# A change to a kernel

A Trainium2 kernel in raw Bass. Each change is traced through the code before it is run; then its result is given, and at the end why.

## The inputs

From the reference program:

~~~python
kernel_name = 'mk_rec_standalone_d1_rec_r8_21c91a'
~~~

The reference program's inputs, by name, type and shape:

~~~text
r_dense: float32 [512, 13]
r_sparse_idx: int32 [512, 26]
L0_rec_emb_tables: float32 [26, 12500, 64]
L0_rec_dw1: float32 [13, 64]
L0_rec_db1: float32 [64]
L0_rec_dw2: float32 [64, 64]
L0_rec_db2: float32 [64]
L0_rec_ow1: float32 [2079, 512]
L0_rec_ob1: float32 [512]
L0_rec_ow2: float32 [512, 256]
L0_rec_ob2: float32 [256]
L0_rec_ow3: float32 [256, 128]
L0_rec_ob3: float32 [128]
L0_rec_ow4: float32 [128, 1]
L0_rec_ob4: float32 [1]
~~~

## The kernel

This version passes the check below.

~~~python
from contextlib import ExitStack
import concourse.bass as bass
from concourse import mybir
B = 512
NF = 26
V = 12500
D = 64
ND = 13
NE = NF + 1
H1, H2, H3 = 512, 256, 128
P = 128
TILES = B // P
FIELD_CHUNKS = NF // 2
QUAD = 32
QUAD_COLS = [(1, 7), (7, 13), (13, 20), (20, 27)]
SLOTS = 7
ONES_ROW = NE
CHUNKS = FIELD_CHUNKS + SLOTS
W_GROUP = 4
W_GROUPS = CHUNKS // W_GROUP
W_RING = 3
FREE_AT = {0: 4, 8: 8, 16: 12, 24: 13}
HALF = P // 2
GRPS = HALF // 4
DENSE_X, DENSE_W1, DENSE_W2, DENSE_B1, DENSE_B2 = 0, B, B + D, B + 2 * D, B + 2 * D + 1
DENSE_COLS = B + 2 * D + 2
IDENT, OW2, OW3 = 0, P, P + 4 * H2
OW4 = OW3 + 2 * H3
OB2, OB3, OB4 = OW4 + 1, OW4 + 3, OW4 + 4
SMALL_COLS = OW4 + 5
F32 = mybir.dt.float32
F32R = mybir.dt.float32r
I32 = mybir.dt.int32
ACT = mybir.ActivationFunctionType
ALU = mybir.AluOpType
def build(nc, idx, tables, dense_pack, small_pack, w1, out):
    with ExitStack() as ctx:
        def sb(name, shape, dt=F32):
            return ctx.enter_context(nc.sbuf_tensor(name, shape, dt))
        def ps(name, shape):
            return ctx.enter_context(nc.psum_tensor(name, shape, F32))
        def sem(name):
            return ctx.enter_context(nc.semaphore(name))
        idx_raw = sb("idx_raw", [P, TILES, NF], I32)
        idx_wrap = sb("idx_wrap", [P, TILES, NF], I32)
        idx_pos = sb("idx_pos", [P, TILES, NF], I32)
        idx_lim = sb("idx_lim", [P, TILES, NF], I32)
        table_base = sb("table_base", [P, TILES, NF], I32)
        rows = sb("rows", [P, TILES, NF], I32)
        tile_rows = sb("tile_rows", [P, 2, NF], I32)
        gathered = sb("gathered", [P, NF, D])
        dense_sb = sb("dense_sb", [D, DENSE_COLS])
        small = sb("small", [P, SMALL_COLS])
        dense_h = sb("dense_h", [D, B])
        dense_emb = sb("dense_emb", [D, B])
        w_raw = sb("w_raw", [P, W_RING, W_GROUP, H1])
        w_hi = sb("w_hi", [P, CHUNKS, H1], F32R)
        w_lo = sb("w_lo", [P, CHUNKS, H1], F32R)
        emb = sb("emb", [P, NE, P])
        x_hi = sb("x_hi", [P, FIELD_CHUNKS, P], F32R)
        x_lo = sb("x_lo", [P, FIELD_CHUNKS, P], F32R)
        pairs = sb("pairs", [P, SLOTS, P])
        p_hi = sb("p_hi", [P, SLOTS, P], F32R)
        p_lo = sb("p_lo", [P, SLOTS, P], F32R)
        z1 = sb("z1", [P, H1])
        z1t = sb("z1t", [P, H1 // P, P])
        z2t = sb("z2t", [P, H2 // P, P])
        z3t = sb("z3t", [P, P])
        y = sb("y", [1, B])
        ident = small[:, IDENT:IDENT + P]
        ow2 = small[:, OW2:OW2 + 4 * H2].rearrange("p (k n) -> p k n", k=4)
        ow3 = small[:, OW3:OW3 + 2 * H3].rearrange("p (k n) -> p k n", k=2)
        ow4 = small[:, OW4:OW4 + 1]
        turned = [ps(f"turned{i}", [P, 4 * P]) for i in range(2)]
        acc = ps("acc", [P, H1])
        inter = [ps(f"inter{i}", [P, 512]) for i in range(2)]
        bank_a, bank_b, bank_c = (ps(f"bank_{x}", [P, 512]) for x in "abc")
        dense_mm1, dense_mm2 = bank_a[0:D, :], bank_b[0:D, :]
        z1_turned = [bank_a[:, 0:2 * P], bank_b[:, 0:2 * P]]
        z2_ps = [bank_c[:, 0:P], bank_a[:, 0:P]]
        z3_ps = bank_b[:, 0:P]
        y_ps = bank_c[0:1, 0:P]
        idx_in = sem("idx_in")
        base_made = sem("base_made")
        idx_step = sem("idx_step")
        rows_ready = sem("rows_ready")
        rows_copied = sem("rows_copied")
        dense_in = sem("dense_in")
        small_in = sem("small_in")
        w_in = [sem(f"w_in{i}") for i in range(W_RING)]
        w_hi_done = sem("w_hi_done")
        w_lo_done = sem("w_lo_done")
        dense_mm = sem("dense_mm")
        dense_act = sem("dense_act")
        ones_set = sem("ones_set")
        chunk_in = [sem(f"chunk_in{c}") for c in range(FIELD_CHUNKS)]
        chunk_free = sem("chunk_free")
        hi_done = sem("hi_done")
        raw_done = sem("raw_done")
        pool_went_on = sem("pool_went_on")
        pe_went_on = sem("pe_went_on")
        lo_done = sem("lo_done")
        dense_placed = sem("dense_placed")
        inter_done = sem("inter_done")
        moved_act = sem("moved_act")
        moved_dve = sem("moved_dve")
        p_hi_done = sem("p_hi_done")
        p_lo_done = sem("p_lo_done")
        acc_done = sem("acc_done")
        z1_done = sem("z1_done")
        z1_turn = sem("z1_turn")
        z1t_done = sem("z1t_done")
        z2_mm = sem("z2_mm")
        z2_act = sem("z2_act")
        z2_dve = sem("z2_dve")
        z3_mm = sem("z3_mm")
        z3_act = sem("z3_act")
        y_mm = sem("y_mm")
        y_done = sem("y_done")
        y_out = sem("y_out")
        block = ctx.enter_context(nc.Block())
        def moved(k, j, q):
            lo, hi = QUAD_COLS[q]
            src = inter[k][QUAD * j:QUAD * j + NE, 0:GRPS * NF].rearrange("p (n g) -> p n g", g=NF)
            dst = pairs[QUAD * q:QUAD * q + NE, 0:hi - lo, HALF * k:HALF * (k + 1)]
            return src[:, :, lo - 1:hi - 1], dst.rearrange("p s (n j) -> p n s j", j=4)[:, :, :, j]
        SPLIT_SLOTS = [(0, 4), (4, SLOTS)]
        @block.sync
        def _(sp):
            sp.dma_start(idx_raw[:], idx).then_inc(idx_in, 16)
            for g in range(W_GROUPS):
                if g >= W_RING:
                    sp.wait_ge(w_lo_done, g - W_RING + 1)
                sp.dma_start(w_raw[:, g % W_RING], w1[:, g * W_GROUP:(g + 1) * W_GROUP, :]) \
                  .then_inc(w_in[g % W_RING], 16)
            sp.wait_ge(y_done, TILES)
            sp.dma_start(out, y[:]).then_inc(y_out, 16)
            sp.wait_ge(y_out, 16)
        @block.gpsimd
        def _(pool):
            nc.gpsimd.iota(table_base[:], pattern=[[0, TILES], [V, NF]], base=0,
                           channel_multiplier=0).then_inc(base_made, 1)
            pool.wait_ge(rows_ready, 1)
            with pool.Fori(0, TILES // 2) as pair:
                for half in range(2):
                    t = pair * 2 + half
                    nc.gpsimd.tensor_copy(tile_rows[:, half, :], rows[:, bass.ds(t, 1), :]) \
                      .then_inc(rows_copied, 1)
                    pool.wait_ge(rows_copied, t + 1)
                    for s in range(NF):
                        c = s // 2
                        if s in FREE_AT:
                            pool.wait_ge(chunk_free, t * FIELD_CHUNKS + FREE_AT[s])
                            pool.sem_inc(pool_went_on, 1)
                        pool.indirect_dma_start(
                            out=gathered[:, s, :], out_offset=None, in_=tables,
                            in_offset=bass.IndirectOffsetOnAxis(ap=tile_rows[:, half, s:s + 1], axis=0),
                        ).then_inc(chunk_in[c], 16)
        @block.tensor
        def _(pe):
            pe.sem_inc(chunk_free, FIELD_CHUNKS)
            pe.wait_ge(dense_in, 16)
            nc.tensor.matmul(dense_mm1, dense_sb[0:ND, DENSE_W1:DENSE_W1 + D],
                             dense_sb[0:ND, DENSE_X:DENSE_X + B], start=True, stop=True).then_inc(dense_mm, 1)
            pe.wait_ge(dense_act, 1)
            nc.tensor.matmul(dense_mm2, dense_sb[:, DENSE_W2:DENSE_W2 + D],
                             dense_h[:], start=True, stop=True).then_inc(dense_mm, 1)
            pe.wait_ge(small_in, 16)
            def product(hi, lo, chunk, first=False, last=False):
                nc.tensor.matmul(acc[:], hi, w_hi[:, chunk, :], start=first, stop=False)
                nc.tensor.matmul(acc[:], hi, w_lo[:, chunk, :], start=False, stop=False)
                return nc.tensor.matmul(acc[:], lo, w_hi[:, chunk, :], start=False, stop=last)
            with pe.Fori(0, TILES) as t:
                def field_product(c):
                    if c % W_GROUP == 0:
                        pe.wait_ge(w_lo_done, c // W_GROUP + 1)
                    pe.wait_ge(lo_done, t * FIELD_CHUNKS + c + 1)
                    product(x_hi[:, c, :], x_lo[:, c, :], c, first=(c == 0))
                for c in range(FIELD_CHUNKS):
                    bank = turned[c % 2]
                    pe.wait_ge(chunk_in[c], t * 32 + 32)
                    if c >= 2:
                        pe.wait_ge(raw_done, t * NF + 2 * (c - 1))
                    nc.tensor.transpose(bank[:, 0:P], gathered[:, 2 * c:2 * c + 2, :]
                                        .rearrange("p f d -> p (f d)"), ident)
                    nc.tensor.transpose(bank[0:D, P:2 * P], gathered[:, 2 * c + 1, :], ident) \
                      .then_inc(chunk_free, 1)
                    if c:
                        field_product(c - 1)
                field_product(FIELD_CHUNKS - 1)
                pe.wait_ge(raw_done, (t + 1) * NF)
                pe.wait_ge(dense_placed, t + 1)
                pe.sem_inc(pe_went_on, 1)
                for b in range(P):
                    k, j, n = b // HALF, b % 4, b % HALF // 4
                    mm = nc.tensor.matmul(inter[k][QUAD * j:QUAD * j + NE, n * NF:(n + 1) * NF],
                                          emb[0:D, :, b], emb[0:D, 1:NE, b], start=True, stop=True)
                    if b % HALF == HALF - 1:
                        mm.then_inc(inter_done, 1)
                for n, (lo, hi) in enumerate(SPLIT_SLOTS):
                    pe.wait_ge(p_lo_done, t * 2 + n + 1)
                    if n == 0:
                        pe.wait_ge(w_lo_done, W_GROUPS)
                    for s in range(lo, hi):
                        mm = product(p_hi[:, s, :], p_lo[:, s, :], FIELD_CHUNKS + s, last=(s == SLOTS - 1))
                mm.then_inc(acc_done, 1)
                for k in range(H1 // P):
                    if k % 2 == 0:
                        pe.wait_ge(z1_done, t * 2 + k // 2 + 1)
                    mm = nc.tensor.transpose(z1_turned[k // 2][:, k % 2 * P:(k % 2 + 1) * P],
                                             z1[:, k * P:(k + 1) * P], ident)
                    if k % 2:
                        mm.then_inc(z1_turn, 1)
                for m in range(H2 // P):
                    for k in range(H1 // P):
                        if m == 0 and k % 2 == 0:
                            pe.wait_ge(z1t_done, t * 2 + k // 2 + 1)
                        mm = nc.tensor.matmul(z2_ps[m], ow2[:, k, m * P:(m + 1) * P],
                                              z1t[:, k, :], start=(k == 0), stop=(k == H1 // P - 1))
                    mm.then_inc(z2_mm, 1)
                pe.wait_ge(z2_act, t + 1)
                nc.tensor.matmul(z3_ps, ow3[:, 0, :], z2t[:, 0, :], start=True, stop=False)
                pe.wait_ge(z2_dve, t + 1)
                nc.tensor.matmul(z3_ps, ow3[:, 1, :], z2t[:, 1, :], start=False, stop=True) \
                  .then_inc(z3_mm, 1)
                pe.wait_ge(z3_act, t + 1)
                nc.tensor.matmul(y_ps, ow4, z3t[:], start=True, stop=True).then_inc(y_mm, 1)
        @block.scalar
        def _(act):
            act.dma_start(dense_sb[:], dense_pack).then_inc(dense_in, 16)
            act.dma_start(small[:], small_pack).then_inc(small_in, 16)
            act.wait_ge(dense_mm, 1)
            nc.scalar.activation(dense_h[:], dense_mm1, ACT.Relu,
                                 bias=dense_sb[:, DENSE_B1:DENSE_B1 + 1]).then_inc(dense_act, 1)
            act.wait_ge(dense_mm, 2)
            nc.scalar.activation(dense_emb[:], dense_mm2, ACT.Relu,
                                 bias=dense_sb[:, DENSE_B2:DENSE_B2 + 1]).then_inc(dense_act, 1)
            for g in range(W_GROUPS):
                act.wait_ge(w_in[g % W_RING], 16 * (g // W_RING + 1))
                nc.scalar.activation(w_hi[:, g * W_GROUP:(g + 1) * W_GROUP, :], w_raw[:, g % W_RING],
                                     ACT.Copy).then_inc(w_hi_done, 1)
            act.wait_ge(small_in, 16)
            with act.Fori(0, TILES) as t:
                for c in range(FIELD_CHUNKS):
                    bank = turned[c % 2]
                    act.wait_ge(chunk_free, t * FIELD_CHUNKS + FIELD_CHUNKS + c + 1)
                    nc.scalar.activation(emb[:, 1 + 2 * c, :], bank[:, 0:P], ACT.Copy).then_inc(raw_done, 1)
                    nc.scalar.activation(emb[0:D, 2 + 2 * c, :], bank[0:D, P:2 * P], ACT.Copy).then_inc(raw_done, 1)
                for k in range(2):
                    act.wait_ge(inter_done, t * 2 + k + 1)
                    for j in range(2):
                        for q in range(4):
                            src, dst = moved(k, j, q)
                            last = nc.scalar.activation(dst, src, ACT.Copy)
                    last.then_inc(moved_act, 1)
                act.wait_ge(moved_act, t * 2 + 2)
                act.wait_ge(moved_dve, t * 2 + 2)
                for lo, hi in SPLIT_SLOTS:
                    nc.scalar.activation(p_hi[:, lo:hi, :], pairs[:, lo:hi, :], ACT.Copy).then_inc(p_hi_done, 1)
                act.wait_ge(acc_done, t + 1)
                for k in range(2):
                    half = slice(k * H1 // 2, (k + 1) * H1 // 2)
                    nc.scalar.activation(z1[:, half], acc[:, half], ACT.Relu).then_inc(z1_done, 1)
                act.wait_ge(z2_mm, t * 2 + 1)
                nc.scalar.activation(z2t[:, 0, :], z2_ps[0], ACT.Relu,
                                     bias=small[:, OB2:OB2 + 1]).then_inc(z2_act, 1)
                act.wait_ge(z3_mm, t + 1)
                nc.scalar.activation(z3t[:], z3_ps, ACT.Relu,
                                     bias=small[:, OB3:OB3 + 1]).then_inc(z3_act, 1)
        @block.vector
        def _(dve):
            dve.wait_ge(idx_in, 16)
            nc.vector.tensor_scalar(idx_wrap[:], idx_raw[:], 0, V, ALU.is_lt, ALU.mult).then_inc(idx_step, 1)
            dve.wait_ge(idx_step, 1)
            nc.vector.tensor_tensor(idx_pos[:], idx_raw[:], idx_wrap[:], ALU.add).then_inc(idx_step, 1)
            dve.wait_ge(idx_step, 2)
            nc.vector.tensor_scalar(idx_lim[:], idx_pos[:], 0, V - 1, ALU.max, ALU.min).then_inc(idx_step, 1)
            dve.wait_ge(idx_step, 3)
            dve.wait_ge(base_made, 1)
            nc.vector.tensor_tensor(rows[:], idx_lim[:], table_base[:], ALU.add).then_inc(rows_ready, 1)
            nc.vector.memset(pairs[:], 1.0).then_inc(ones_set, 1)
            for g in range(W_GROUPS):
                dve.wait_ge(w_hi_done, g + 1)
                part = slice(g * W_GROUP, (g + 1) * W_GROUP)
                nc.vector.tensor_tensor(w_lo[:, part, :], w_raw[:, g % W_RING], w_hi[:, part, :],
                                        ALU.subtract).then_inc(w_lo_done, 1)
            dve.wait_ge(dense_act, 2)
            dve.wait_ge(ones_set, 1)
            dve.wait_ge(small_in, 16)
            with dve.Fori(0, TILES) as t:
                tile = bass.ds(t * P, P)
                nc.vector.tensor_copy(emb[0:D, 0, :], dense_emb[:, tile])
                nc.vector.tensor_copy(pairs[0:D, SLOTS - 1, :], dense_emb[:, tile]).then_inc(dense_placed, 1)
                for c in range(FIELD_CHUNKS):
                    dve.wait_ge(raw_done, t * NF + 2 * c + 1)
                    nc.vector.tensor_copy(x_hi[:, c, :], emb[:, 1 + 2 * c, :]).then_inc(hi_done, 1)
                    dve.wait_ge(hi_done, t * FIELD_CHUNKS + c + 1)
                    nc.vector.tensor_tensor(x_lo[:, c, :], emb[:, 1 + 2 * c, :], x_hi[:, c, :],
                                            ALU.subtract).then_inc(lo_done, 1)
                for k in range(2):
                    dve.wait_ge(inter_done, t * 2 + k + 1)
                    for j in range(2, 4):
                        for q in range(4):
                            src, dst = moved(k, j, q)
                            last = nc.vector.tensor_copy(dst, src)
                    last.then_inc(moved_dve, 1)
                for n, (lo, hi) in enumerate(SPLIT_SLOTS):
                    dve.wait_ge(p_hi_done, t * 2 + n + 1)
                    nc.vector.tensor_tensor(p_lo[:, lo:hi, :], pairs[:, lo:hi, :], p_hi[:, lo:hi, :],
                                            ALU.subtract).then_inc(p_lo_done, 1)
                for k in range(2):
                    dve.wait_ge(z1_turn, t * 2 + k + 1)
                    nc.vector.tensor_copy(z1t[:, 2 * k:2 * k + 2, :],
                                          z1_turned[k].rearrange("p (k b) -> p k b", k=2)).then_inc(z1t_done, 1)
                dve.wait_ge(z2_mm, t * 2 + 2)
                nc.vector.tensor_scalar(z2t[:, 1, :], z2_ps[1], small[:, OB2 + 1:OB2 + 2], 0.0,
                                        ALU.add, ALU.max).then_inc(z2_dve, 1)
                dve.wait_ge(y_mm, t + 1)
                nc.vector.tensor_scalar(y[:, tile], y_ps, small[0:1, OB4:OB4 + 1], None,
                                        ALU.add).then_inc(y_done, 1)
def lay_out(inputs):
    import numpy as np
    def given(name):
        return np.asarray(inputs[name])
    ow1 = given("L0_rec_ow1")
    w1 = np.zeros((P, CHUNKS, H1), ow1.dtype)
    fields = ow1[D:NE * D].reshape(FIELD_CHUNKS, P, H1)
    w1[:, 0:FIELD_CHUNKS] = fields.transpose(1, 0, 2)
    for q, (lo, hi) in enumerate(QUAD_COLS):
        for g in range(lo, hi):
            for f in range(g):
                pair = NE * D + f * NE - f * (f + 1) // 2 + g - f - 1
                w1[QUAD * q + f, FIELD_CHUNKS + g - lo] = ow1[pair]
    w1[0:D, CHUNKS - 1] = ow1[0:D]
    w1[ONES_ROW, FIELD_CHUNKS] = given("L0_rec_ob1")
    dense_pack = np.zeros((D, DENSE_COLS), ow1.dtype)
    dense_pack[0:ND, DENSE_X:DENSE_X + B] = given("r_dense").T
    dense_pack[0:ND, DENSE_W1:DENSE_W1 + D] = given("L0_rec_dw1")
    dense_pack[:, DENSE_W2:DENSE_W2 + D] = given("L0_rec_dw2")
    dense_pack[:, DENSE_B1] = given("L0_rec_db1")
    dense_pack[:, DENSE_B2] = given("L0_rec_db2")
    small = np.zeros((P, SMALL_COLS), ow1.dtype)
    small[:, IDENT:IDENT + P] = np.eye(P, dtype=ow1.dtype)
    small[:, OW2:OW2 + 4 * H2] = given("L0_rec_ow2").reshape(4, P, H2).transpose(1, 0, 2).reshape(P, -1)
    small[:, OW3:OW3 + 2 * H3] = given("L0_rec_ow3").reshape(2, P, H3).transpose(1, 0, 2).reshape(P, -1)
    small[:, OW4:OW4 + 1] = given("L0_rec_ow4")
    small[:, OB2:OB2 + 2] = given("L0_rec_ob2").reshape(2, P).T
    small[:, OB3] = given("L0_rec_ob3")
    small[0, OB4] = given("L0_rec_ob4")[0]
    idx = given("r_sparse_idx").reshape(TILES, P, NF).transpose(1, 0, 2)
    return {
        "idx": np.ascontiguousarray(idx),
        "tables": given("L0_rec_emb_tables").reshape(NF * V, D),
        "dense_pack": dense_pack,
        "small_pack": small,
        "w1": w1,
    }
def kernel(**inputs):
    import concourse.bacc as bacc
    from concourse.bass_utils import run_bass_kernel_spmd
    nc = bacc.Bacc("TRN2", target_bir_lowering=False, num_devices=1)
    arrays = lay_out(inputs)
    args = [nc.dram_tensor(name, a.shape, mybir.dt.from_np(a.dtype), kind="ExternalInput").ap()
            for name, a in arrays.items()]
    out = nc.dram_tensor("out", (1, B), F32, kind="ExternalOutput").ap()
    build(nc, *args, out)
    got = run_bass_kernel_spmd(nc, [arrays], core_ids=[0])
    return got.results[0]["out"].reshape(B, 1)
~~~

## The check

Each version is built for the chip and then run in the instruction-level simulator with its race detector on. The run must end, and the outputs must be finite and agree with the reference within bounds. A version can fail by a data race, a semaphore race, a deadlock, NaN or inf, wrong values, a read of memory that it has not written, or a refusal by the build. The simulator fills memory that was never written with NaN and refuses most reads of bytes that still belong to an earlier tile. The race detector takes semaphore waits and drains, with what follows from them, as order. Queue order serves between TensorE's matmuls and transposes, except in the row-tile case below; on another engine it does not order a compute instruction's write after an earlier compute instruction's read, whatever the distance. It also counts as data races, when nothing orders them, two engines on one PSUM bank and 32-partition quadrant, reads included; two matmuls from different row tiles of one tiling mode into one bank and quadrant; and two Pool instructions in which different Q7 cores both read or both write the same 16 partitions, the cores being counted from each operand's start partition. A wait on an engine's compute instruction covers its earlier compute instructions. Most reads of SBUF or PSUM bytes last written under another tensor's name are refused, padding included.

## Change 1, to the kernel above

~~~diff
--- before.py
+++ after.py
@@ -12,9 +12,16 @@
 TILES = B // P
 FIELD_CHUNKS = NF // 2
 QUAD = 32
-QUAD_COLS = [(1, 7), (7, 13), (13, 20), (20, 27)]
 SLOTS = 7
-ONES_ROW = NE
+EARLY_CHUNKS = 8
+EARLY = 2 * EARLY_CHUNKS // 4
+QUAD_SLOTS = [6, 6, 7, 7]
+PLACES = 4 * SLOTS
+DENSE_PLACE = SLOTS - 1
+IDLE_PLACE = 2 * SLOTS - 1
+SPARSE_PLACES = ([SLOTS * q + s for q in range(4) for s in range(EARLY)]
+                 + [SLOTS * q + s for q in range(4) for s in range(EARLY, QUAD_SLOTS[q])])
+ONES_ROW = PLACES
 CHUNKS = FIELD_CHUNKS + SLOTS
 W_GROUP = 4
 W_GROUPS = CHUNKS // W_GROUP
@@ -22,6 +29,8 @@
 FREE_AT = {0: 4, 8: 8, 16: 12, 24: 13}
 HALF = P // 2
 GRPS = HALF // 4
+AHEAD = 5
+LAST = TILES - 1
 DENSE_X, DENSE_W1, DENSE_W2, DENSE_B1, DENSE_B2 = 0, B, B + D, B + 2 * D, B + 2 * D + 1
 DENSE_COLS = B + 2 * D + 2
 IDENT, OW2, OW3 = 0, P, P + 4 * H2
@@ -56,7 +65,7 @@
         w_raw = sb("w_raw", [P, W_RING, W_GROUP, H1])
         w_hi = sb("w_hi", [P, CHUNKS, H1], F32R)
         w_lo = sb("w_lo", [P, CHUNKS, H1], F32R)
-        emb = sb("emb", [P, NE, P])
+        emb = sb("emb", [P, PLACES, P])
         x_hi = sb("x_hi", [P, FIELD_CHUNKS, P], F32R)
         x_lo = sb("x_lo", [P, FIELD_CHUNKS, P], F32R)
         pairs = sb("pairs", [P, SLOTS, P])
@@ -74,12 +83,12 @@
         turned = [ps(f"turned{i}", [P, 4 * P]) for i in range(2)]
         acc = ps("acc", [P, H1])
         inter = [ps(f"inter{i}", [P, 512]) for i in range(2)]
-        bank_a, bank_b, bank_c = (ps(f"bank_{x}", [P, 512]) for x in "abc")
+        bank_a, bank_b = (ps(f"bank_{x}", [P, 512]) for x in "ab")
         dense_mm1, dense_mm2 = bank_a[0:D, :], bank_b[0:D, :]
         z1_turned = [bank_a[:, 0:2 * P], bank_b[:, 0:2 * P]]
-        z2_ps = [bank_c[:, 0:P], bank_a[:, 0:P]]
-        z3_ps = bank_b[:, 0:P]
-        y_ps = bank_c[0:1, 0:P]
+        z2_ps = [bank_a[:, 0:P], bank_b[:, 0:P]]
+        z3_ps = bank_a[:, 0:P]
+        y_ps = bank_b[0:1, 0:P]
         idx_in = sem("idx_in")
         base_made = sem("base_made")
         idx_step = sem("idx_step")
@@ -119,12 +128,19 @@
         y_done = sem("y_done")
         y_out = sem("y_out")
         block = ctx.enter_context(nc.Block())
-        def moved(k, j, q):
-            lo, hi = QUAD_COLS[q]
-            src = inter[k][QUAD * j:QUAD * j + NE, 0:GRPS * NF].rearrange("p (n g) -> p n g", g=NF)
-            dst = pairs[QUAD * q:QUAD * q + NE, 0:hi - lo, HALF * k:HALF * (k + 1)]
-            return src[:, :, lo - 1:hi - 1], dst.rearrange("p s (n j) -> p n s j", j=4)[:, :, :, j]
-        SPLIT_SLOTS = [(0, 4), (4, SLOTS)]
+        SPLIT_SLOTS = [(0, EARLY), (EARLY, SLOTS)]
+        def place(s):
+            return SPARSE_PLACES[s]
+        def move(copy, k, quads, lo, hi):
+            for j in quads:
+                for q in range(4):
+                    top = min(hi, QUAD_SLOTS[q])
+                    src = inter[k][QUAD * j:QUAD * j + PLACES, 0:GRPS * PLACES] \
+                        .rearrange("p (n g) -> p n g", g=PLACES)[:, :, SLOTS * q + lo:SLOTS * q + top]
+                    dst = pairs[QUAD * q:QUAD * q + PLACES, lo:top, HALF * k:HALF * (k + 1)] \
+                        .rearrange("p s (n j) -> p n s j", j=4)[:, :, :, j]
+                    last = copy(dst, src)
+            return last
         @block.sync
         def _(sp):
             sp.dma_start(idx_raw[:], idx).then_inc(idx_in, 16)
@@ -170,40 +186,42 @@
                 nc.tensor.matmul(acc[:], hi, w_hi[:, chunk, :], start=first, stop=False)
                 nc.tensor.matmul(acc[:], hi, w_lo[:, chunk, :], start=False, stop=False)
                 return nc.tensor.matmul(acc[:], lo, w_hi[:, chunk, :], start=False, stop=last)
-            with pe.Fori(0, TILES) as t:
-                def field_product(c):
-                    if c % W_GROUP == 0:
-                        pe.wait_ge(w_lo_done, c // W_GROUP + 1)
-                    pe.wait_ge(lo_done, t * FIELD_CHUNKS + c + 1)
-                    product(x_hi[:, c, :], x_lo[:, c, :], c, first=(c == 0))
-                for c in range(FIELD_CHUNKS):
-                    bank = turned[c % 2]
-                    pe.wait_ge(chunk_in[c], t * 32 + 32)
-                    if c >= 2:
-                        pe.wait_ge(raw_done, t * NF + 2 * (c - 1))
-                    nc.tensor.transpose(bank[:, 0:P], gathered[:, 2 * c:2 * c + 2, :]
-                                        .rearrange("p f d -> p (f d)"), ident)
-                    nc.tensor.transpose(bank[0:D, P:2 * P], gathered[:, 2 * c + 1, :], ident) \
-                      .then_inc(chunk_free, 1)
-                    if c:
-                        field_product(c - 1)
-                field_product(FIELD_CHUNKS - 1)
-                pe.wait_ge(raw_done, (t + 1) * NF)
+            def turn(t, c):
+                bank = turned[c % 2]
+                pe.wait_ge(chunk_in[c], t * 32 + 32)
+                if c >= 2:
+                    pe.wait_ge(raw_done, t * NF + 2 * (c - 1))
+                nc.tensor.transpose(bank[:, 0:P], gathered[:, 2 * c:2 * c + 2, :]
+                                    .rearrange("p f d -> p (f d)"), ident)
+                nc.tensor.transpose(bank[0:D, P:2 * P], gathered[:, 2 * c + 1, :], ident) \
+                  .then_inc(chunk_free, 1)
+            def field_product(t, c):
+                if c % W_GROUP == 0:
+                    pe.wait_ge(w_lo_done, c // W_GROUP + 1)
+                pe.wait_ge(lo_done, t * FIELD_CHUNKS + c + 1)
+                product(x_hi[:, c, :], x_lo[:, c, :], c, first=(c == 0))
+            def interactions(t, chunks, lo, hi):
+                pe.wait_ge(raw_done, t * NF + 2 * chunks)
                 pe.wait_ge(dense_placed, t + 1)
                 pe.sem_inc(pe_went_on, 1)
                 for b in range(P):
                     k, j, n = b // HALF, b % 4, b % HALF // 4
-                    mm = nc.tensor.matmul(inter[k][QUAD * j:QUAD * j + NE, n * NF:(n + 1) * NF],
-                                          emb[0:D, :, b], emb[0:D, 1:NE, b], start=True, stop=True)
+                    to = inter[k][QUAD * j:QUAD * j + PLACES, n * PLACES:(n + 1) * PLACES]
+                    of = emb[0:D, :, b]
+                    if hi - lo < SLOTS:
+                        to = to.rearrange("p (q s) -> p q s", q=4)[:, :, lo:hi]
+                        of = of.rearrange("p (q s) -> p q s", q=4)[:, :, lo:hi]
+                    mm = nc.tensor.matmul(to, emb[0:D, :, b], of, start=True, stop=True)
                     if b % HALF == HALF - 1:
                         mm.then_inc(inter_done, 1)
-                for n, (lo, hi) in enumerate(SPLIT_SLOTS):
-                    pe.wait_ge(p_lo_done, t * 2 + n + 1)
-                    if n == 0:
-                        pe.wait_ge(w_lo_done, W_GROUPS)
-                    for s in range(lo, hi):
-                        mm = product(p_hi[:, s, :], p_lo[:, s, :], FIELD_CHUNKS + s, last=(s == SLOTS - 1))
-                mm.then_inc(acc_done, 1)
+            def pair_product(t, part):
+                pe.wait_ge(p_lo_done, t * 2 + part + 1)
+                pe.wait_ge(w_lo_done, W_GROUPS)
+                for s in range(*SPLIT_SLOTS[part]):
+                    mm = product(p_hi[:, s, :], p_lo[:, s, :], FIELD_CHUNKS + s, last=(s == SLOTS - 1))
+                if part:
+                    mm.then_inc(acc_done, 1)
+            def z1_to_features(t):
                 for k in range(H1 // P):
                     if k % 2 == 0:
                         pe.wait_ge(z1_done, t * 2 + k // 2 + 1)
@@ -211,6 +229,7 @@
                                              z1[:, k * P:(k + 1) * P], ident)
                     if k % 2:
                         mm.then_inc(z1_turn, 1)
+            def layer2(t):
                 for m in range(H2 // P):
                     for k in range(H1 // P):
                         if m == 0 and k % 2 == 0:
@@ -218,13 +237,62 @@
                         mm = nc.tensor.matmul(z2_ps[m], ow2[:, k, m * P:(m + 1) * P],
                                               z1t[:, k, :], start=(k == 0), stop=(k == H1 // P - 1))
                     mm.then_inc(z2_mm, 1)
+            def layer3(t):
                 pe.wait_ge(z2_act, t + 1)
                 nc.tensor.matmul(z3_ps, ow3[:, 0, :], z2t[:, 0, :], start=True, stop=False)
                 pe.wait_ge(z2_dve, t + 1)
                 nc.tensor.matmul(z3_ps, ow3[:, 1, :], z2t[:, 1, :], start=False, stop=True) \
                   .then_inc(z3_mm, 1)
+            def layer4(t):
                 pe.wait_ge(z3_act, t + 1)
                 nc.tensor.matmul(y_ps, ow4, z3t[:], start=True, stop=True).then_inc(y_mm, 1)
+            for c in range(AHEAD):
+                turn(0, c)
+                if c:
+                    field_product(0, c - 1)
+            field_product(0, AHEAD - 1)
+            with pe.Fori(0, LAST) as t:
+                for c in range(AHEAD, FIELD_CHUNKS):
+                    turn(t, c)
+                    if c > AHEAD:
+                        field_product(t, c - 1)
+                field_product(t, FIELD_CHUNKS - 1)
+                interactions(t, FIELD_CHUNKS, 0, SLOTS)
+                turn(t + 1, 0)
+                turn(t + 1, 1)
+                pair_product(t, 0)
+                turn(t + 1, 2)
+                pair_product(t, 1)
+                turn(t + 1, 3)
+                z1_to_features(t)
+                field_product(t + 1, 0)
+                turn(t + 1, 4)
+                field_product(t + 1, 1)
+                layer2(t)
+                field_product(t + 1, 2)
+                layer3(t)
+                field_product(t + 1, 3)
+                layer4(t)
+                field_product(t + 1, 4)
+            for c in range(AHEAD, EARLY_CHUNKS):
+                turn(LAST, c)
+                if c > AHEAD:
+                    field_product(LAST, c - 1)
+            field_product(LAST, EARLY_CHUNKS - 1)
+            interactions(LAST, EARLY_CHUNKS, 0, EARLY)
+            for c in range(EARLY_CHUNKS, FIELD_CHUNKS):
+                turn(LAST, c)
+                if c > EARLY_CHUNKS:
+                    field_product(LAST, c - 1)
+                if c == EARLY_CHUNKS + 1:
+                    pair_product(LAST, 0)
+            interactions(LAST, FIELD_CHUNKS, EARLY, SLOTS)
+            field_product(LAST, FIELD_CHUNKS - 1)
+            pair_product(LAST, 1)
+            z1_to_features(LAST)
+            layer2(LAST)
+            layer3(LAST)
+            layer4(LAST)
         @block.scalar
         def _(act):
             act.dma_start(dense_sb[:], dense_pack).then_inc(dense_in, 16)
@@ -240,33 +308,58 @@
                 nc.scalar.activation(w_hi[:, g * W_GROUP:(g + 1) * W_GROUP, :], w_raw[:, g % W_RING],
                                      ACT.Copy).then_inc(w_hi_done, 1)
             act.wait_ge(small_in, 16)
-            with act.Fori(0, TILES) as t:
-                for c in range(FIELD_CHUNKS):
-                    bank = turned[c % 2]
-                    act.wait_ge(chunk_free, t * FIELD_CHUNKS + FIELD_CHUNKS + c + 1)
-                    nc.scalar.activation(emb[:, 1 + 2 * c, :], bank[:, 0:P], ACT.Copy).then_inc(raw_done, 1)
-                    nc.scalar.activation(emb[0:D, 2 + 2 * c, :], bank[0:D, P:2 * P], ACT.Copy).then_inc(raw_done, 1)
+            def raw(t, c):
+                bank = turned[c % 2]
+                act.wait_ge(chunk_free, t * FIELD_CHUNKS + FIELD_CHUNKS + c + 1)
+                nc.scalar.activation(emb[:, place(2 * c), :], bank[:, 0:P], ACT.Copy).then_inc(raw_done, 1)
+                nc.scalar.activation(emb[0:D, place(2 * c + 1), :], bank[0:D, P:2 * P], ACT.Copy) \
+                  .then_inc(raw_done, 1)
+            def moves(n, lo, hi):
                 for k in range(2):
-                    act.wait_ge(inter_done, t * 2 + k + 1)
-                    for j in range(2):
-                        for q in range(4):
-                            src, dst = moved(k, j, q)
-                            last = nc.scalar.activation(dst, src, ACT.Copy)
-                    last.then_inc(moved_act, 1)
-                act.wait_ge(moved_act, t * 2 + 2)
-                act.wait_ge(moved_dve, t * 2 + 2)
-                for lo, hi in SPLIT_SLOTS:
-                    nc.scalar.activation(p_hi[:, lo:hi, :], pairs[:, lo:hi, :], ACT.Copy).then_inc(p_hi_done, 1)
+                    act.wait_ge(inter_done, n + k + 1)
+                    move(lambda dst, src: nc.scalar.activation(dst, src, ACT.Copy), k, (0, 1), lo, hi) \
+                        .then_inc(moved_act, 1)
+                act.wait_ge(moved_act, n + 2)
+                act.wait_ge(moved_dve, n + 2)
+            def pairs_hi(part):
+                part = slice(*SPLIT_SLOTS[part])
+                nc.scalar.activation(p_hi[:, part, :], pairs[:, part, :], ACT.Copy).then_inc(p_hi_done, 1)
+            def z1_relu(t):
                 act.wait_ge(acc_done, t + 1)
                 for k in range(2):
                     half = slice(k * H1 // 2, (k + 1) * H1 // 2)
                     nc.scalar.activation(z1[:, half], acc[:, half], ACT.Relu).then_inc(z1_done, 1)
+            def z2_z3_relu(t):
                 act.wait_ge(z2_mm, t * 2 + 1)
                 nc.scalar.activation(z2t[:, 0, :], z2_ps[0], ACT.Relu,
                                      bias=small[:, OB2:OB2 + 1]).then_inc(z2_act, 1)
                 act.wait_ge(z3_mm, t + 1)
                 nc.scalar.activation(z3t[:], z3_ps, ACT.Relu,
                                      bias=small[:, OB3:OB3 + 1]).then_inc(z3_act, 1)
+            for c in range(AHEAD):
+                raw(0, c)
+            with act.Fori(0, LAST) as t:
+                for c in range(AHEAD, FIELD_CHUNKS):
+                    raw(t, c)
+                moves(t * 2, 0, SLOTS)
+                pairs_hi(0)
+                pairs_hi(1)
+                for c in range(3):
+                    raw(t + 1, c)
+                z1_relu(t)
+                for c in range(3, AHEAD):
+                    raw(t + 1, c)
+                z2_z3_relu(t)
+            for c in range(AHEAD, EARLY_CHUNKS):
+                raw(LAST, c)
+            moves(LAST * 2, 0, EARLY)
+            pairs_hi(0)
+            for c in range(EARLY_CHUNKS, FIELD_CHUNKS):
+                raw(LAST, c)
+            moves(LAST * 2 + 2, EARLY, SLOTS)
+            pairs_hi(1)
+            z1_relu(LAST)
+            z2_z3_relu(LAST)
         @block.vector
         def _(dve):
             dve.wait_ge(idx_in, 16)
@@ -279,45 +372,72 @@
             dve.wait_ge(base_made, 1)
             nc.vector.tensor_tensor(rows[:], idx_lim[:], table_base[:], ALU.add).then_inc(rows_ready, 1)
             nc.vector.memset(pairs[:], 1.0).then_inc(ones_set, 1)
+            nc.vector.memset(emb[:, IDLE_PLACE, :], 0.0).then_inc(ones_set, 1)
             for g in range(W_GROUPS):
                 dve.wait_ge(w_hi_done, g + 1)
                 part = slice(g * W_GROUP, (g + 1) * W_GROUP)
                 nc.vector.tensor_tensor(w_lo[:, part, :], w_raw[:, g % W_RING], w_hi[:, part, :],
                                         ALU.subtract).then_inc(w_lo_done, 1)
             dve.wait_ge(dense_act, 2)
-            dve.wait_ge(ones_set, 1)
+            dve.wait_ge(ones_set, 2)
             dve.wait_ge(small_in, 16)
-            with dve.Fori(0, TILES) as t:
+            def dense_place(t):
                 tile = bass.ds(t * P, P)
-                nc.vector.tensor_copy(emb[0:D, 0, :], dense_emb[:, tile])
+                nc.vector.tensor_copy(emb[0:D, DENSE_PLACE, :], dense_emb[:, tile])
                 nc.vector.tensor_copy(pairs[0:D, SLOTS - 1, :], dense_emb[:, tile]).then_inc(dense_placed, 1)
-                for c in range(FIELD_CHUNKS):
-                    dve.wait_ge(raw_done, t * NF + 2 * c + 1)
-                    nc.vector.tensor_copy(x_hi[:, c, :], emb[:, 1 + 2 * c, :]).then_inc(hi_done, 1)
-                    dve.wait_ge(hi_done, t * FIELD_CHUNKS + c + 1)
-                    nc.vector.tensor_tensor(x_lo[:, c, :], emb[:, 1 + 2 * c, :], x_hi[:, c, :],
-                                            ALU.subtract).then_inc(lo_done, 1)
+            def split(t, c):
+                x = emb[:, place(2 * c), :]
+                dve.wait_ge(raw_done, t * NF + 2 * c + 1)
+                nc.vector.tensor_copy(x_hi[:, c, :], x).then_inc(hi_done, 1)
+                dve.wait_ge(hi_done, t * FIELD_CHUNKS + c + 1)
+                nc.vector.tensor_tensor(x_lo[:, c, :], x, x_hi[:, c, :], ALU.subtract).then_inc(lo_done, 1)
+            def moves(n, lo, hi):
                 for k in range(2):
-                    dve.wait_ge(inter_done, t * 2 + k + 1)
-                    for j in range(2, 4):
-                        for q in range(4):
-                            src, dst = moved(k, j, q)
-                            last = nc.vector.tensor_copy(dst, src)
-                    last.then_inc(moved_dve, 1)
-                for n, (lo, hi) in enumerate(SPLIT_SLOTS):
-                    dve.wait_ge(p_hi_done, t * 2 + n + 1)
-                    nc.vector.tensor_tensor(p_lo[:, lo:hi, :], pairs[:, lo:hi, :], p_hi[:, lo:hi, :],
-                                            ALU.subtract).then_inc(p_lo_done, 1)
+                    dve.wait_ge(inter_done, n + k + 1)
+                    move(nc.vector.tensor_copy, k, (2, 3), lo, hi).then_inc(moved_dve, 1)
+            def pairs_lo(t, part):
+                dve.wait_ge(p_hi_done, t * 2 + part + 1)
+                part = slice(*SPLIT_SLOTS[part])
+                nc.vector.tensor_tensor(p_lo[:, part, :], pairs[:, part, :], p_hi[:, part, :],
+                                        ALU.subtract).then_inc(p_lo_done, 1)
+            def z1_features(t):
                 for k in range(2):
                     dve.wait_ge(z1_turn, t * 2 + k + 1)
                     nc.vector.tensor_copy(z1t[:, 2 * k:2 * k + 2, :],
                                           z1_turned[k].rearrange("p (k b) -> p k b", k=2)).then_inc(z1t_done, 1)
+            def z2_and_y(t):
                 dve.wait_ge(z2_mm, t * 2 + 2)
                 nc.vector.tensor_scalar(z2t[:, 1, :], z2_ps[1], small[:, OB2 + 1:OB2 + 2], 0.0,
                                         ALU.add, ALU.max).then_inc(z2_dve, 1)
                 dve.wait_ge(y_mm, t + 1)
-                nc.vector.tensor_scalar(y[:, tile], y_ps, small[0:1, OB4:OB4 + 1], None,
+                nc.vector.tensor_scalar(y[:, bass.ds(t * P, P)], y_ps, small[0:1, OB4:OB4 + 1], None,
                                         ALU.add).then_inc(y_done, 1)
+            dense_place(0)
+            for c in range(AHEAD):
+                split(0, c)
+            with dve.Fori(0, LAST) as t:
+                for c in range(AHEAD, FIELD_CHUNKS):
+                    split(t, c)
+                moves(t * 2, 0, SLOTS)
+                pairs_lo(t, 0)
+                pairs_lo(t, 1)
+                dense_place(t + 1)
+                for c in range(3):
+                    split(t + 1, c)
+                z1_features(t)
+                for c in range(3, AHEAD):
+                    split(t + 1, c)
+                z2_and_y(t)
+            for c in range(AHEAD, EARLY_CHUNKS):
+                split(LAST, c)
+            moves(LAST * 2, 0, EARLY)
+            pairs_lo(LAST, 0)
+            for c in range(EARLY_CHUNKS, FIELD_CHUNKS):
+                split(LAST, c)
+            moves(LAST * 2 + 2, EARLY, SLOTS)
+            pairs_lo(LAST, 1)
+            z1_features(LAST)
+            z2_and_y(LAST)
 def lay_out(inputs):
     import numpy as np
     def given(name):
@@ -326,11 +446,12 @@
     w1 = np.zeros((P, CHUNKS, H1), ow1.dtype)
     fields = ow1[D:NE * D].reshape(FIELD_CHUNKS, P, H1)
     w1[:, 0:FIELD_CHUNKS] = fields.transpose(1, 0, 2)
-    for q, (lo, hi) in enumerate(QUAD_COLS):
-        for g in range(lo, hi):
-            for f in range(g):
-                pair = NE * D + f * NE - f * (f + 1) // 2 + g - f - 1
-                w1[QUAD * q + f, FIELD_CHUNKS + g - lo] = ow1[pair]
+    places = [DENSE_PLACE, *SPARSE_PLACES]
+    for g in range(1, NE):
+        q, slot = divmod(places[g], SLOTS)
+        for f in range(g):
+            pair = NE * D + f * NE - f * (f + 1) // 2 + g - f - 1
+            w1[QUAD * q + places[f], FIELD_CHUNKS + slot] = ow1[pair]
     w1[0:D, CHUNKS - 1] = ow1[0:D]
     w1[ONES_ROW, FIELD_CHUNKS] = given("L0_rec_ob1")
     dense_pack = np.zeros((D, DENSE_COLS), ow1.dtype)
~~~

### Trace

1. The hunks, in order.
- Constants: `QUAD_COLS` gives way to `QUAD_SLOTS`, `PLACES` = 28, `DENSE_PLACE` = 6, `IDLE_PLACE` = 13, `SPARSE_PLACES`, `EARLY` = 4, `ONES_ROW` = 28.
- `AHEAD` = 5, `LAST` = 3.
- `emb` grows to [128, 28, 128].
- `bank_c` goes; `z2_ps`, `z3_ps`, `y_ps` move onto `bank_a` and `bank_b`.
- `move` replaces `moved`: 28 rows, 448 columns of `inter`.
- TensorE: five chunks of tile t+1 run inside the tail of tile t; tile 3 is peeled and its interactions are split in two.
- ScalarE: the same order for `raw`, `moves`, `pairs_hi` and the relus.
- VectorE: a memset of `emb[:, 13, :]`, `ones_set` waited to 2, `dense_place(t + 1)` placed after `pairs_lo(t, 1)`.
- `lay_out`: pair weights are indexed by place.

2. Places and shapes. `SPARSE_PLACES` is 0-3, 7-10, 14-17, 21-24, then 4, 5, 11, 12, 18-20, 25-27: 26 entries, equal to `NF`. With 6 and 13 all 28 places are written. Place 13 is zeroed, `dve.wait_ge(ones_set, 2)` precedes `dense_place(0)`, and `pe.wait_ge(dense_placed, t + 1)` carries that to the first matmul. Odd fields fill rows 0:64, which is all the matmul reads. `GRPS * PLACES` = 448 columns fit the 512 of a bank, and each output starts at partition 0, 32, 64 or 96 with 28 rows. PSUM now takes 7 banks.

3. Values. Does `move` overwrite the dense slot or the ones row? Quadrants 0 and 1 stop at slot 6 exclusive, so `pairs[0:D, 6, :]` stays dense; rows reach 27 of each quadrant, so row 28 keeps its 1.0 and meets the bias. On tile 3 the early interactions read late places that still hold tile 2. An early column g has weights only on rows `places[f]` with f < g, all early or dense, so the stale rows are finite and meet zero weights.

4. Progress, t = 0. `turn(1, 2)` needs `raw_done` ≥ 28, given by `raw(1, 0)`, which needs `chunk_free` ≥ 27 from `turn(1, 0)`. `turn(1, 3)` needs 30 from `raw(1, 1)`. ScalarE then runs `raw(1, 2)` and waits `acc_done` ≥ 1, which `pair_product(0, 1)` gives before `turn(1, 3)`. `turn(1, 4)` needs 32, already given. `layer3(0)` needs `z2_act`, behind `raw(1, 4)`, and `z2_dve`, behind `split(1, 4)`; both depend on `turn(1, 4)`, which TensorE issues earlier. Pool's gathers for tile 1 need `chunk_free` ≥ 17 and 21, reached during tile 0. Trips 1 and 2 add 26, 13 and 2 per tile. Tile 3: `inter_done` runs 7, 8, then 9, 10, and `moves(6, …)` and `moves(8, …)` wait those values; `p_lo_done` 7 and 8 match `pair_product(3, 0)` and `(3, 1)`. No cycle appears.

5. `acc`. `field_product(t + 1, 0)` starts a new group; can it overwrite what `z1_relu(t)` reads? `z1_to_features(t)` comes first and waits `z1_done` ≥ `t * 2 + 2` at k = 2, which covers both relus. Ordered.

6. `turned`, `emb`, `x_hi`. `turn(1, 0)` writes `turned[0]`, last read by `raw(0, 12)`; `interactions` has waited `raw_done` ≥ 26. `raw(1, 0)` writes place 0. Its TensorE readers precede the transpose that raises `chunk_free` to 27, and its VectorE reader `split(0, 0)` is covered by `act.wait_ge(moved_dve, n + 2)`. `split(1, c)` rewrites `x_hi[:, c, :]` after `raw_done`, which follows a transpose issued after TensorE waited `lo_done` ≥ 13 and ran tile 0's products. That chain also orders VectorE's own earlier read.

7. `bank_a` and `bank_b`. The Trainium skill, in "PSUM — Partial Sum Buffer", warns that two engines on one bank and quadrant collide even at different addresses, so each handover needs a wait. `z2_ps[0]` (a) is written after `z1t_done` ≥ `t * 2 + 1`; `z2_ps[1]` (b) after `t * 2 + 2`, waited at m = 0, k = 2. `z3_ps` (a) follows `pe.wait_ge(z2_act, t + 1)`; `y_ps` (b) follows `pe.wait_ge(z2_dve, t + 1)`. The next tile's transposes into both banks wait `z1_done`, which covers ScalarE's read of `z3_ps` and, through `moved_dve`, VectorE's read of `y_ps`. Every handover has its wait.

8. `inter` and the moved slots of `pairs`. `interactions(1, …)` follows `pe.wait_ge(p_lo_done, 2)`, which follows `p_hi_done` ≥ 2 and both `moved_*` waits, so tile 0's reads of `inter` and `pairs` are over. On tile 3 the second interactions follow `pair_product(LAST, 0)`, whose wait for `p_lo_done` ≥ 7 covers the early moves of both engines in the same way.

9. `dense_place(t + 1)`, first copy. It writes `emb[0:D, 6, :]`, read only by `interactions(t)`. VectorE has waited `inter_done` ≥ `t * 2 + 2` in `moves`, and that wait covers all 128 matmuls.

10. `dense_place(t + 1)`, second copy: `nc.vector.tensor_copy(pairs[0:D, SLOTS - 1, :], dense_emb[:, tile])`. It writes slot 6, partitions 0-63. Who reads those bytes for tile t? `pairs_hi(1)` on ScalarE reads `pairs[:, 4:7, :]`; `dve.wait_ge(p_hi_done, t * 2 + part + 1)` with value 2 orders that read. `pairs_lo(t, 1)` on VectorE also reads them: `tensor_tensor(p_lo[:, part, :], pairs[:, part, :], p_hi[:, part, :], ALU.subtract).then_inc(p_lo_done, 1)`. VectorE's stream at t = 0 is: wait `p_hi_done` ≥ 2, the subtract, the `emb` copy, the `pairs` copy. Does anything order the write after the subtract's read? `dense_place` holds no wait, and VectorE never waits on `p_lo_done`. The last wait comes before the subtract, so it cannot cover it. The removed loop had the cover: the copy opened the next trip, behind `dve.wait_ge(y_mm, t + 1)`, and `y_mm` followed TensorE's wait on `p_lo_done`. That wait now sits in `z2_and_y(t)`, after the copy. The check gives VectorE's queue order no force for a write after an earlier read, at any distance, so the one instruction in between does not help. The read and the write of `pairs[0:64, 6, :]` are unordered at t = 0, 1 and 2.

11. Semaphores. `ones_set` takes two increments from VectorE and is waited at the full 2. `chunk_in[c]` is waited at `t * 32 + 32`, and its next increments come behind Pool's `chunk_free` wait, which follows the transposes after that wait. `inter_done` and `moved_*` each have one producing engine.

12. Weighing. Steps 2 to 9 and 11 close. Step 10 leaves a write after a read on VectorE with no wait between them; it does not depend on the schedule and is met on the first loop trip, before the peeled tile. The strided matmul output of tile 3 steps only along columns inside one bank, and the printed lines show no ground for a refusal. The forecast is a data race on `pairs[0:64, 6, :]` between `pairs_lo(0, 1)` and `dense_place(1)`.

Verdict before the run: it fails with a data race (chance of passing: 6 in 100).

### Result

The version failed with a data race.

~~~text
RaceCondition: Single-core race (core 0)
WRITE(pairs) without proper synchronization with prior op READ(pairs) which is DVE instruction #57, but this WRITE is only synchronized with DVE instructions through #55.
Prior Instruction I-1444 : DVE TensorTensor wait:S[p_hi_done]>=R[DVE_tmp_1430] out=[dt.float32r@p_lo_set+512:[[896, 128], [1, 384]]] in=[dt.float32@pairs_set+512:[[896, 128], [1, 384]], dt.float32r@p_hi_set+512:[[896, 128], [1, 384]]] op=AluOpType.subtract  update:S[p_lo_done]++1
Current Instruction I-1454 : DVE TensorCopy out=[dt.float32@pairs_set+768:[[896, 64], [1, 128]]] in=[dt.float32@dense_emb_set:R[DVE_tmp_1452][[512, 64], [1, 128]]]  update:S[dense_placed]++1
~~~

## Trying a fix

Step 10 found this fault. The prior read I-1444, DVE #57, is the subtract in `pairs_lo(t, 1)`; the current write I-1454 is `dense_place(t + 1)`'s second copy, at slot 6's offset 768, synchronized only through #55. VectorE needs a wait counting that subtract before its refill; the loop alone has this adjacency.

~~~diff
--- before.py
+++ after.py
@@ -422,4 +422,5 @@
                 pairs_lo(t, 0)
                 pairs_lo(t, 1)
+                dve.wait_ge(p_lo_done, t * 2 + 2)
                 dense_place(t + 1)
                 for c in range(3):
~~~

The subtract of `pairs_lo(t, 1)` is increment `t * 2 + 2` of `p_lo_done`, so the wait covers its read before either dense copy. VectorE alone raises that semaphore and has already issued the subtract, so no cycle arises, and later increments follow the wait. No count or space changes. The peeled tile refills no dense slot. What remains is a second fault hidden behind the first, perhaps in tile 3; the handovers recounted there all have waits. Chance of passing: 88 in 100.

The patched version passed the check.

The run confirms that `dve.wait_ge(p_lo_done, t * 2 + 2)` closes the race on `pairs` and that no second fault shows under this check; the patched version was not run on a chip. The patch cures the fault and keeps the whole change. Only the `pairs` copy needed the wait. The wait could stand between the two copies instead, which no run tested.

## Why change 1 failed

The rule is the check's: off TensorE, queue order does not order a compute instruction's write after an earlier compute instruction's read. Before the change, `dve.wait_ge(y_mm, t + 1)` stood between them and followed TensorE's wait on `p_lo_done`.

Harm on a chip is unsettled: the Trainium skill, in "VectorE: DVE Perf Modes", reports stale data for a read after a write, removed by one intervening op, which is a different hazard (not run).

The trace in hindsight. Step 10 decided it: it listed the readers of `pairs[0:64, 6, :]`, found the subtract of `pairs_lo(t, 1)` uncovered, and named the cover that the move took away. The value of the `p_hi_done` wait and the copy's source offset are in registers, so the first trip is likely rather than stated. The patched version keeps the bank handovers of step 7, the split interactions of steps 3 and 8 and the strided matmul output of step 12 unchanged, so the build and the simulator accept them; that settles nothing about the chip.

To carry over. When a change moves the next tile's write earlier in a VectorE stream, list every reader of those bytes, VectorE's own instructions included, and find a wait that stands after the last reader and covers it. Check whether the wait that used to cover the write now comes behind it.
